# A change to a kernel

A Trainium2 kernel in raw Bass. Each change is traced through the code before it is run; then its result is given, and at the end why.

## The inputs

From the reference program:

~~~python
kernel_name = 'mk_conv_preact_d1_conv_nchw64_r2_933e22'
~~~

The reference program's inputs, by name, type and shape:

~~~text
x: float32 [4, 32, 128, 128]
L0_conv_qw: float32 [32, 32, 3, 3]
L0_conv_qb: float32 [32]
L0_conv_kw: float32 [32, 32, 3, 3]
L0_conv_kb: float32 [32]
L0_conv_vw: float32 [32, 32, 3, 3]
L0_conv_vb: float32 [32]
L0_conv_gq: float32 [128]
L0_conv_bq: float32 [128]
L0_conv_gk: float32 [128]
L0_conv_bk: float32 [128]
L0_conv_gv: float32 [128]
L0_conv_bv: float32 [128]
L0_conv_bias_table: float32 [225, 8]
L0_conv_proj_w: float32 [128, 128]
L0_conv_proj_b: float32 [128]
L0_conv_c1w: float32 [32, 32, 3, 3]
L0_conv_c1b: float32 [32]
L0_conv_c2w: float32 [32, 32, 3, 3]
L0_conv_c2b: float32 [32]
~~~

## The kernel

This version passes the check below. Parts that the changes do not touch are left out, as marked.

~~~python
from contextlib import ExitStack
import numpy as np
import concourse.bass as bass
from concourse import mybir
F32 = mybir.dt.float32
F16 = mybir.dt.float16
BF16 = mybir.dt.bfloat16
ALU = mybir.AluOpType
ACT = mybir.ActivationFunctionType
AX = mybir.AxisListType
P = 128
B, C, IMG = 4, 32, 128
WIN = 16
TS = WIN // 2
TOK = TS * TS
E = 4 * C
HEADS = 8
HD = E // HEADS
HP = HEADS // 2
NROW = IMG // WIN
NWIN = IMG // WIN
PAIRS = NROW * NWIN // 2
G = IMG // 2
NT = G * G
HROWS = WIN + 2
HALF = TS + 1
NPAIR = NWIN // 2
QKV = 3 * E
VW = 2 * HD + 1
GN_EPS = 1e-5
LN_EPS = 1e-5
SCALE = (C // HEADS) ** -0.5
XN_UP = 64.0
W_TOP = 16.0
F16_TOP = 60000.0
LN_BOUND = float(E) ** 0.5
GN_BOUND = float(IMG)
GQ, BQ, GK, BK, GV, BV, PB, C1B, EVEN, ODD, C2B, EVEN2, ODD2, WIN0, WIN1 = range(15)
NVEC = 15
T1R = 5
T1N = (G + 1) // T1R
T2R = 8
T2N = G // T2R
def conv_attention(nc, x_al, x_sh, wqkv, bqkv, bias_t, proj_t, vecs, w1, w2, ident, sel_mean, sel_ones, out):
    with ExitStack() as ctx:
        def sb(name, shape, dt=F32):
            return ctx.enter_context(nc.sbuf_tensor(name, shape, dt))
        def psum(name, shape, dt=F32):
            return ctx.enter_context(nc.psum_tensor(name, shape, dt))
        def sem(name):
            return ctx.enter_context(nc.semaphore(name))
        y_ps = [psum(f"y_ps{i}", [P, 512]) for i in range(2)]
        t_ps = psum("t_ps", [P, 2, 2, P])
        s_ps = psum("s_ps", [P, 2, 512])
        pt_ps = psum("pt_ps", [P, HP, P])
        o_bank = psum("o_bank", [P, 512])
        o_ps = o_bank[:, 0:HP * 2 * VW].rearrange("p (h w d) -> p h w d", h=HP, w=2)
        ox_ps = psum("ox_ps", [P, 512])
        vec = sb("vec", [P, NVEC])
        idf = sb("idf", [P, P])
        selm = sb("selm", [P, P])
        ones_f = sb("ones_f", [P, P])
        ones_b = sb("ones_b", [P, P], BF16)
        wst = sb("wst", [P, 4, QKV])
        w_hi = sb("w_hi", [P, 4, QKV], F16)
        w_lo = sb("w_lo", [P, 4, QKV], F16)
        bst = sb("bst", [P, QKV])
        b_parts = sb("b_parts", [P, QKV], BF16)
        b_tmp = sb("b_tmp", [P, QKV], BF16)
        biasS = sb("biasS", [P, 2, HP * TOK])
        projw = sb("projw", [P, P])
        projg = sb("projg", [P, P])
        w1s = sb("w1s", [P, 4, P])
        w2s = sb("w2s", [P, 4, P])
        w1_hi = sb("w1_hi", [P, 4, P], F16)
        w1_lo = sb("w1_lo", [P, 4, P], F16)
        w2_hi = sb("w2_hi", [P, 4, P], F16)
        w2_lo = sb("w2_lo", [P, 4, P], F16)
        A_VEC, A_PROJ, A_C1, A_C2 = 3, 11, 12, 13
        amax = sb("amax", [P, 14])
        amax_all = sb("amax_all", [P, 14])
        top = sb("top", [16, 1])
# ... lines 83 to 86 left out
        up = sb("up", [P, 2])
# ... lines 88 to 106 left out
        xr = sb("xr", [P, G, G])
# ... lines 108 to 117 left out
        ot = [sb(f"ot{i}", [P, 512]) for i in range(2)]
# ... lines 119 to 154 left out
        setup_pe = sem("setup_pe")
# ... lines 156 to 179 left out
        qkt_done = sem("qkt_done")
        scores_done = sem("scores_done")
        biased = sem("biased")
# ... lines 183 to 185 left out
        ptr_done = sem("ptr_done")
        pt_copied = sem("pt_copied")
# ... lines 188 to 191 left out
        ot_copied = sem("ot_copied")
        proj_done = sem("proj_done")
        xr_added = sem("xr_added")
# ... lines 195 to 204 left out
        ADD0 = 1
        HEAD = range(-5, 4)
        c_ps = [y_ps[0][:, :], y_ps[1][:, :], s_ps[:, 0, :], s_ps[:, 1, :]]
        def head(b, step, last=None):
            for i in HEAD:
                step(i, b * PAIRS, b * (PAIRS // 2), b * NROW, b * (NROW // 2), 0, b, last=last)
        def steps(e, b, step, followed):
            for i in range(HEAD.stop, PAIRS + 5):
                step(i, b * PAIRS, b * (PAIRS // 2), b * NROW, b * (NROW // 2), 0, b, followed)
        def rows_of(t, z):
            return t[:, :, z, 2 * TS * (1 - z):2 * TS * (TS + 1 - z)]
        def by_head(y):
            return y.rearrange("p (y h x) -> p h y x", y=2, h=HEADS)
        c1_in = {28: (0,), 29: (1,), 30: (2,), 31: (3,), 32: (4, 5), 33: (6, 7), 34: (8,), 35: (9,), 36: (10,)}
        t_bank = t_ps[:, :, :, :].rearrange("p t m n -> p (t m n)")
        c1_bank = [t_bank if t == 10 else c_ps[t % 2 if t < 4 else (t + 2) % 4] for t in range(T1N)]
        pt_bank = pt_ps[:, :, :].rearrange("p h n -> p (h n)")
        c2_bank = [c_ps[3], c_ps[2], pt_bank, o_bank[:, :], ox_ps[:, :], pt_bank, o_bank[:, :], ox_ps[:, :]]
        c2_in = {-5: (0,), -4: (1,), -3: (2,), -2: (3,), -1: (4,), 0: (5,), 1: (6,), 2: (7,)}
        result_in = {-4: (0,), -3: (1,), -2: (2,), -1: (3,), 0: (4,), 1: (5,), 2: (6,), 3: (7,)}
        start_in = {-2: 0, -1: 1, 2: 2, 3: 3}
        bias_in = {21: (0,), 23: (1,), 25: (2,), 27: (3,), 28: (4,), 29: (5,), 30: (6, 7)}
        stats_in = {22: (0,), 24: (1,), 26: (2,), 27: (3,), 28: (4, 5, 6, 7)}
        split_in = {11: (0,), 15: (1,), 19: (2,), 23: (3,), 27: (4,), 31: (5,), 33: (6,)}
        low_in = {32: (0, 1, 2, 3), 33: (4, 5), 35: (6, 7, 8)}
        RAW1 = 4
        BORDER1 = 10
        def images(image):
            for b in range(B):
                image(b, b < B - 1)
        def has(n):
            return 0 <= n < PAIRS
        block = ctx.enter_context(nc.Block())
        @block.sync
        def _(sp):
            def load(dst, src, done):
                sp.dma_start(dst[tuple(slice(None) for _ in dst.shape)], src).then_inc(done, 16)
            for dst, src in ((wst, wqkv), (vec, vecs), (idf, ident), (bst, bqkv), (ones_f, sel_ones),
                             (selm, sel_mean)):
                load(dst, src, loaded_qkv)
            def load_image(b):
                for k in range(4):
                    cols = slice(NT // 4 * k, NT // 4 * (k + 1))
                    sp.dma_start(xst[:, cols], x_al[b, :, cols]).then_inc(loaded_xst[k], 16)
            def row(b, r):
                if r >= 2:
                    sp.wait_ge(xn_done, b * NROW + r)
                else:
                    sp.wait_ge(xn_done, b * NROW + 1)
                sp.dma_start(xs[r % 2][:, :, :, :], x_sh[b, :, r, :].rearrange("p (m z t) -> p m z t", m=NPAIR, z=2)).then_inc(
                    loaded_xs[r % 2], 16)
            def image(b, followed):
# ... lines 257 to 279 left out
        def _(v):
            n = [0]
            def link(ins):
                n[0] += 1
                ins.then_inc(setup_dve, 1)
                v.wait_ge(setup_dve, n[0])
            v.memset(neg_half[:, :], -0.5).then_inc(xr_begun, 1)
            v.memset(wait_slot[:, :], 0.0).then_inc(xn_done, 1)
            v.memset(q_aff[:, :, :], 0.0)
            v.memset(xn_aff[:, :], 0.0).then_inc(xr_added, ADD0)
            v.memset(pbias[:, :], 0.0).then_inc(y_ready, 1)
            v.memset(up[:, :], 0.0).then_inc(stored, 16)
            v.memset(gm[:, :], 0.0)
            v.memset(w_up[:, :], 0.0)
            v.memset(y_up[:, :], 0.0)
            v.memset(ones_r[:, :], 1.0)
            def spread(n, lo, hi):
                v.wait_ge(spread_pe, 2 * n + 1)
                v.tensor_reduce(top[0:hi - lo, :], t_ps[0:hi - lo, 0, 0, :], AX.X, ALU.max).then_inc(topped, 1)
                v.wait_ge(topped, n + 1)
                v.tensor_scalar(top_diag[0:hi - lo, 0:hi - lo], idf[0:hi - lo, 0:hi - lo], top[0:hi - lo, 0:1], None,
                                ALU.mult).then_inc(amax_done, 1)
                v.wait_ge(spread_pe, 2 * n + 2)
                link(v.tensor_copy(amax_all[:, lo:hi], t_ps[:, 0, 0, 0:hi - lo]))
# ... lines 304 to 307 left out
            v.tensor_reduce(amax[:, A_VEC:A_PROJ], vec[:, 0:C1B + 1].unsqueeze(2), AX.X, ALU.max,
                            apply_absolute_value=True).then_inc(amax_done, 1)
            v.tensor_copy(ones_b[:, :], ones_f[:, :])
            spread(0, 0, A_PROJ)
# ... lines 312 to 320 left out
            def low_weights():
                for t in range(3):
                    cols = slice(E * t, E * (t + 1))
                    v.wait_ge(w_hi_done, t + 1)
                    v.scalar_tensor_tensor(w_lo[:, :, cols], wst[:, :, cols], sw[:, t:t + 1], w_hi[:, :, cols],
                                           ALU.mult, ALU.subtract).then_inc(weights_ready, 1)
            def qk_scales():
                for par in range(2):
                    v.tensor_scalar(q_aff[:, par, :], vec[:, GQ:BQ + 1], vec[:, EVEN + par:EVEN + par + 1], SCALE,
                                    ALU.mult, ALU.mult)
                    v.tensor_scalar(k_aff[:, par, :], vec[:, GK:BK + 1], vec[:, EVEN2 + par:EVEN2 + par + 1], None,
                                    ALU.mult)
                link(v.tensor_scalar(eps_y[:, :], eps_y[:, :], LN_EPS, None, ALU.mult))
            def largest():
                v.wait_ge(loaded_consts, 16 * 4)
                v.tensor_reduce(amax[:, A_PROJ:A_PROJ + 1], projw[:, :], AX.X, ALU.max, apply_absolute_value=True)
                v.tensor_reduce(amax[:, A_C1:A_C1 + 1], w1s[:, :, :], AX.XY, ALU.max, apply_absolute_value=True)
                v.tensor_reduce(amax[:, A_C2:A_C2 + 1], w2s[:, :, :], AX.XY, ALU.max, apply_absolute_value=True).then_inc(
                    amax_done, 1)
            def conv_scales():
                spread(1, A_PROJ, A_C2 + 1)
                a_vec = lambda k: amax_all[:, A_VEC + k:A_VEC + k + 1]
                v.tensor_scalar(wtop[:, :], amax_all[:, A_C1:A_C2 + 1], 1e-15, None, ALU.max)
                link(v.scalar_tensor_tensor(vb[:, 0:1], a_vec(GV), LN_BOUND, a_vec(BV), ALU.mult, ALU.add))
                v.reciprocal(w_up[:, :], wtop[:, :])
                link(v.scalar_tensor_tensor(vb[:, 1:2], amax_all[:, A_PROJ:A_PROJ + 1], float(E), vb[:, 0:1],
                                            ALU.mult, ALU.mult))
                v.tensor_scalar(w_up[:, :], w_up[:, :], W_TOP, None, ALU.mult)
                link(v.scalar_tensor_tensor(bound[:, 0:1], vb[:, 1:2], GN_BOUND, a_vec(PB), ALU.add, ALU.add))
                link(v.tensor_scalar(bound[:, 1:2], bound[:, 0:1], wtop[:, 0:1], 9.0 * C, ALU.mult, ALU.mult))
                link(v.tensor_scalar(bound[:, 1:2], bound[:, 1:2], a_vec(C1B), 1e-10, ALU.add, ALU.max))
                link(v.reciprocal(up[:, :], bound[:, :]))
                link(v.tensor_scalar(up[:, :], up[:, :], F16_TOP, None, ALU.mult))
                v.tensor_scalar(x_down[:, :], bound[:, 0:1], 1.0 / F16_TOP, None, ALU.mult)
                link(v.tensor_tensor(y_up[:, :], up[:, :], w_up[:, :], ALU.mult))
                link(v.reciprocal(y_down[:, :], y_up[:, :]))
                v.tensor_scalar(projg[:, :], projw[:, :], vec[:, GV:GV + 1], up[:, 0:1], ALU.mult, ALU.mult)
                v.wait_ge(setup_pe, 1)
                v.tensor_scalar(pbias[:, :], pt_ps[:, 0, 0:1], vec[:, PB:PB + 1], up[:, 0:1], ALU.add, ALU.mult).then_inc(
                    c_scales, 1)
                v.wait_ge(c_scales, 1)
            def low_conv_weights():
                for j, (w, hi, lo) in enumerate(((w1s, w1_hi, w1_lo), (w2s, w2_hi, w2_lo))):
                    v.wait_ge(c_hi_done, j + 1)
                    v.scalar_tensor_tensor(lo[:, :, :], w[:, :, :], w_up[:, j:j + 1], hi[:, :, :], ALU.mult,
                                           ALU.subtract).then_inc(c_scaled, 1)
            def stats(b, j):
                if j % 2 == 0:
                    v.wait_ge(loaded_xst[j // 2], 16 * b + 16)
                ins = v.bn_stats(gst[:, j, :], xst[:, 512 * j:512 * (j + 1)])
                if j == 7:
                    ins.then_inc(gn_chain, 1)
            def moments(b):
                v.wait_ge(gn_chain, b * 7 + 1)
                v.tensor_copy(wait_slot[:, :], vec[:, 0:1])
                v.bn_aggr(gmv[:, :], gst[:, :, :]).then_inc(gn_dve, 1)
            def mean_scale(b):
                v.wait_ge(gn_pe, b * 2 + 1)
                v.tensor_copy(gm[:, 0:1], t_ps[:, 0, 0, 0:1]).then_inc(gn_chain, 1)
                v.wait_ge(gn_chain, b * 7 + 2)
                v.tensor_tensor(gm[:, 1:2], gmv[:, 0:1], gm[:, 0:1], ALU.subtract).then_inc(gn_chain, 1)
                v.wait_ge(gn_chain, b * 7 + 3)
                v.scalar_tensor_tensor(gm[:, 2:3], gm[:, 1:2], gm[:, 1:2], gmv[:, 1:2], ALU.mult, ALU.add).then_inc(
                    gn_dve, 1)
            def variance(b):
                v.wait_ge(gn_pe, b * 2 + 2)
                v.tensor_scalar(gm[:, 3:4], t_ps[:, 0, 0, 0:1], GN_EPS, None, ALU.add).then_inc(gn_dve, 1)
            def row_scales(b):
                v.wait_ge(gn_pool, b + 1)
                v.tensor_scalar(xn_aff[:, 0:1], gm[:, 4:5], XN_UP, None, ALU.mult).then_inc(gn_chain, 1)
                v.wait_ge(gn_chain, b * 7 + 4)
                v.scalar_tensor_tensor(xn_aff[:, 1:2], gm[:, 0:1], -1.0, xn_aff[:, 0:1], ALU.mult, ALU.mult).then_inc(
                    xn_scales, 1)
            def start_scales(b):
                v.tensor_tensor(gm[:, 7:8], gm[:, 4:5], up[:, 0:1], ALU.mult).then_inc(gn_chain, 1)
                v.wait_ge(gn_chain, b * 7 + 5)
                v.tensor_tensor(gm[:, 5:6], gm[:, 0:1], gm[:, 7:8], ALU.mult).then_inc(gn_chain, 1)
                v.wait_ge(gn_chain, b * 7 + 6)
                v.tensor_tensor(gm[:, 6:7], pbias[:, :], gm[:, 5:6], ALU.subtract).then_inc(gn_chain, 1)
                v.wait_ge(gn_chain, b * 7 + 7)
            def row(r, r0):
                v.wait_ge(xn_raw, r0 + (r + 1))
                t = xnf[r % 2][:, :, :, :].rearrange("p m z (n t) -> p (m z n) t", t=2 * TS)
                v.memset(t[0:C, :, 0:2], 0.0)
                v.memset(t[3 * C:4 * C, :, 2 * TS - 2:2 * TS], 0.0).then_inc(xn_done, 1)
            def low(b, t):
                rows = slice(T1R * t, T1R * (t + 1))
                v.wait_ge(gelu_done, b * T1N + (t + 1))
                v.tensor_scalar(h_hi[:, rows, :], hst[t % 6][:, :, :], up[:, 1:2], None, ALU.mult).then_inc(
                    h_hi_done, 1)
                v.wait_ge(h_hi_done, b * T1N + (t + 1))
                v.scalar_tensor_tensor(h_lo[:, rows, :], hst[t % 6][:, :, :], up[:, 1:2], h_hi[:, rows, :],
                                       ALU.mult, ALU.subtract).then_inc(h_split, 1)
# ... lines 414 to 428 left out
            def step(i, p0, h0, r0, rr0, row0, b=None, followed=False, last=None):
# ... lines 430 to 436 left out
                if has(i + 5):
# ... lines 438 to 444 left out
                    v.wait_ge(ln_stats, p0 + (m + 1))
                    v.tensor_copy(wait_slot[:, :], vec[:, 0:1])
                    for t in range(3):
                        ins = v.bn_aggr(ln_mv[m % 2][:, t, :], ln_st[m % 2][:, t, :])
# ... lines 449 to 457 left out
                if has(i):
# ... lines 459 to 461 left out
                    v.tensor_tensor(sc[i % 4][:, :, :, :].rearrange("p (a h) k w -> p a (h k w)", a=2),
                                    s_ps[:, :, 0:256], biasS[:, :, :], ALU.add).then_inc(biased, 1)
                if has(i):
                    v.wait_ge(biased, p0 + (i + 1))
                    if i >= 2:
                        v.wait_ge(shifted, p0 + (i - 1))
                    v.tensor_reduce(mx[i % 2][:, :, :], sc[i % 4][:, :, :, :].rearrange("p h k w -> p h w k"), AX.X,
                                    ALU.max).then_inc(maxed, 1)
                if has(i - 2):
                    m = i - 2
                    v.wait_ge(ptr_done, p0 + (m + 1))
                    if m >= 2:
                        v.wait_ge(pv_done, p0 + (m - 1))
                    v.tensor_copy(pt[m % 2][:, :, :], pt_ps[:, :, :]).then_inc(pt_copied, 1)
                if i % 4 == 1 and 2 <= (i + 11) // 4 < NROW:
                    row((i + 11) // 4, r0)
                if has(i - 3):
# ... lines 479 to 484 left out
                    for par in range(2):
                        q = slice(64 * par, 64 * par + 64)
                        ins = v.tensor_tensor(
                            on[m % 4][q, :, :, :],
                            o_ps[q, :, :, HD * par:HD * (par + 1)].rearrange("p h w d -> p w h d"),
                            rs[m % 2][q, :, :].rearrange("p h w -> p w h").unsqueeze(3).to_broadcast(
                                [64, 2, HP, HD]),
                            ALU.mult)
                    ins.then_inc(normed, 1)
                if i % 4 == 0 and i >= 8:
                    r = (i - 8) // 4
                    v.wait_ge(proj_done, r0 + (r + 1))
                    if i == 8:
                        v.wait_ge(xr_begun, b * 4 + 5)
                    rows = xr[:, TS * r:TS * (r + 1), :].rearrange("p i (w j) -> p w i j", w=NWIN)
                    v.tensor_tensor(rows, rows, ox_ps[:, :].rearrange("p (w i j) -> p w i j", w=NWIN, i=TS),
                                    ALU.add).then_inc(xr_added, 1)
                if followed:
                    for j in stats_in.get(i, ()):
                        stats(b + 1, j)
                    if i == PAIRS - 4:
                        moments(b + 1)
                for t in low_in.get(i, ()):
                    low(b, t)
                if followed and i == PAIRS - 1:
                    row_scales(b + 1)
                    start_scales(b + 1)
            def sum_input(b, t):
                v.wait_ge(xf_biased, b * T2N + (t + 1))
                v.scalar_tensor_tensor(xf[t][:, :], xr[:, T2R * t:T2R * (t + 1), :].rearrange("p i j -> p (i j)"),
                                       x_down[:, 0:1], xf[t][:, :], ALU.mult, ALU.add).then_inc(xr_summed, 1)
            def result(b, t):
                v.wait_ge(c2_done, b * T2N + (t + 1))
                v.wait_ge(xr_summed, b * T2N + (t + 1))
                v.scalar_tensor_tensor(xf[t][:, :], c2_bank[t], y_down[:, 1:2], xf[t][:, :], ALU.mult,
                                       ALU.add).then_inc(y_ready, 1)
            def image(b, followed):
                steps(v, b, step, followed)
# ... lines 523 to 550 left out
        def _(pool):
# ... lines 552 to 569 left out
            def bias_link(ins):
                n[0] += 1
                ins.then_inc(bias_split, 1)
                pool.wait_ge(bias_split, n[0])
# ... lines 574 to 577 left out
            def inverse(b):
                pool.wait_ge(gn_dve, b * 3 + 3)
                pool.tensor_tensor(gm[:, 4:5], gm[:, 3:4], neg_half[:, 0:1], ALU.pow).then_inc(gn_pool, 1)
            def low(r, z, p0, r0, first=False):
                pool.wait_ge(xhi_done, (r0 + r) * 2 + z + 1)
                if r >= 2 or not first:
                    pool.wait_ge(conv_done, p0 + (4 * r - 4))
                pool.tensor_tensor(rows_of(x_lo[r % 2], z), rows_of(xnf[r % 2], z), rows_of(x_hi[r % 2], z),
                                   ALU.subtract).then_inc(xlo_done, 1)
            def split(b, r):
                pool.wait_ge(xr_hi_done, b * NROW + (r + 1))
                rows = slice(TS * r + 1, TS * (r + 1) + 1)
                pool.tensor_tensor(xr_lo[:, rows, 1:G + 1], xr[:, TS * r:TS * (r + 1), :], xr_hi[:, rows, 1:G + 1],
                                   ALU.subtract).then_inc(xr_split, 1)
            def step(i, p0, h0, r0, rr0, row0, b=None, followed=False, last=None):
                if has(i + 5):
                    m = i + 5
                    j = m % 2
                    pool.wait_ge(ln_moments, p0 + (m + 1))
                    if m >= 2:
                        pool.wait_ge(ln_v, p0 + (m - 1))
                    pool.tensor_tensor(ln_ve[j][:, :], ln_mv[j][:, :, 1], eps_y[:, :], ALU.add)
                    pool.tensor_scalar(ln_nm[j][:, :], ln_mv[j][:, :, 0], -1.0, None, ALU.mult).then_inc(
                        ln_var_eps, 1)
                    pool.wait_ge(ln_var_eps, p0 + (m + 1))
                    pool.tensor_tensor(ln_rs[j][:, :], ln_ve[j][:, :], neg_half[:, 0:3], ALU.pow).then_inc(
                        ln_pow, 1)
                    pool.wait_ge(ln_pow, p0 + (m + 1))
                    pool.tensor_tensor(ln_nr[j][:, :], ln_nm[j][:, :], ln_rs[j][:, :], ALU.mult).then_inc(
                        ln_scales, 1)
                    pool.tensor_tensor(ln_vs[j][:, 0, :], vec[:, WIN0:WIN1 + 1],
                                       ln_rs[j][:, 2:3].to_broadcast([P, 2]), ALU.mult)
                    pool.wait_ge(ln_scales, p0 + (m + 1))
                    pool.tensor_tensor(ln_vs[j][:, 1, :], vec[:, WIN0:WIN1 + 1],
                                       ln_nr[j][:, 2:3].to_broadcast([P, 2]), ALU.mult).then_inc(ln_v_scales, 1)
                if has(i):
                    pool.wait_ge(maxed, p0 + (i + 1))
                    pool.tensor_tensor(sc[i % 4][:, :, :, :], sc[i % 4][:, :, :, :],
                                       mx[i % 2][:, :, :].unsqueeze(2).to_broadcast([P, HP, TOK, 2]),
                                       ALU.subtract).then_inc(shifted, 1)
                if 2 <= (i + 8) // 4 < NROW:
                    for z in ((0,), (1,), (), ())[i % 4]:
                        low((i + 8) // 4, z, p0, r0)
                for r in split_in.get(i, ()):
                    split(b, r)
                if followed and i == PAIRS - 1:
                    inverse(b + 1)
                if followed and PAIRS + 1 <= i < PAIRS + 3:
                    for z in range(2):
                        low(i - PAIRS - 1, z, (b + 1) * PAIRS, (b + 1) * NROW)
            def image(b, followed):
                steps(pool, b, step, followed)
                split(b, NROW - 1)
                if followed:
                    head(b + 1, step, b)
# ... lines 633 to 639 left out
        def _(act):
# ... lines 641 to 645 left out
            act.wait_ge(zeroed, 2)
            def row(r, r0, rr0, first=False):
                act.wait_ge(loaded_xs[r % 2], (rr0 + (r // 2 + 1)) * 16)
                if not first:
                    act.wait_ge(xlo_done, (r0 + (r - 1)) * 2)
                act.activation(xnf[r % 2][:, :, :, :], xs[r % 2][:, :, :, :], ACT.Identity, scale=xn_aff[:, 0:1],
                               bias=xn_aff[:, 1:2]).then_inc(xn_raw, 1)
            def high(r, z, p0, r0, first=False):
                act.wait_ge(xn_done, r0 + (r + 1) + 1)
                if r >= 2 or not first:
                    act.wait_ge(conv_done, p0 + (4 * r - 4))
                act.activation(rows_of(x_hi[r % 2], z), rows_of(xnf[r % 2], z), ACT.Copy).then_inc(xhi_done, 1)
            def gelu(b, t, src, **scaled):
                act.activation(hst[t % 6][:, :, :], src, ACT.Gelu, **scaled).then_inc(gelu_done, 1)
            def c1_tile(t):
                return c1_bank[t][:, 0:T1R * (G + 1)].rearrange("p (i j) -> p i j", i=T1R)
            def c1_out(b, t):
                act.wait_ge(c1_done, b * T1N + (t + 1))
                if t >= 6:
                    act.wait_ge(h_split, b * T1N + (t - 5))
                gelu(b, t, c1_tile(t), scale=y_down[:, 0:1], bias=vec[:, C1B:C1B + 1])
            def split(b, r):
                act.wait_ge(xr_added, b * NROW + (r + 1) + ADD0)
                act.activation(xr_hi[:, TS * r + 1:TS * (r + 1) + 1, 1:G + 1], xr[:, TS * r:TS * (r + 1), :],
                               ACT.Copy).then_inc(xr_hi_done, 1)
            def start_xr(k):
                act.activation(xr[:, G // 4 * k:G // 4 * (k + 1), :].rearrange("p i j -> p (i j)"),
                               xst[:, NT // 4 * k:NT // 4 * (k + 1)],
                               ACT.Identity, scale=gm[:, 7:8], bias=gm[:, 6:7]).then_inc(xr_begun, 1)
            def step(i, p0, h0, r0, rr0, row0, b=None, followed=False, last=None):
                if i % 4 == 0 and i >= 8:
                    r = (i - 8) // 4
                    act.wait_ge(ot_done, p0 + (4 * r + 4))
                    if r >= 2:
                        act.wait_ge(proj_done, r0 + (r - 1))
                    for w in range(2):
                        for par in range(2):
                            ins = act.activation(
                                ot[r % 2][64 * par:64 * par + 64, :].rearrange("p (m w t) -> p m w t", w=2, t=TOK)[:, :, w, :],
                                ox_ps[64 * w:64 * w + 64, :].rearrange("p (m a t) -> p m a t", a=2, t=TOK)[:, :, par, :],
                                ACT.Copy)
                    ins.then_inc(ot_copied, 1)
                if i % 4 == 1 and 2 <= (i + 11) // 4 < NROW:
                    row((i + 11) // 4, r0, rr0)
                if 2 <= (i + 9) // 4 < NROW and (i + 1) % 4 < 2:
                    high((i + 9) // 4, (i + 1) % 4, p0, r0)
                if i % 2 == 0 and has(i + 2):
                    h = (i + 2) // 2
                    act.wait_ge(tr_done, p0 + (2 * h + 2))
                    if h >= 2:
                        act.wait_ge(scores_done, p0 + (2 * h - 2))
                    for par in range(2):
                        act.activation(q_m[h % 2][:, :, :, par, :], t_ps[:, 0, :, :].rearrange("p a (t w) -> p a w t", w=2),
                                       ACT.Identity, scale=q_aff[:, par, 0:1], bias=q_aff[:, par, 1:2])
                    for par in range(2):
                        ins = act.activation(k_m[h % 2][:, :, :, par, :],
                                             t_ps[:, 1, :, :].rearrange("p a (t w) -> p a w t", w=2), ACT.Identity,
                                             scale=k_aff[:, par, 0:1], bias=k_aff[:, par, 1:2])
                    ins.then_inc(qkt_done, 1)
                if has(i + 5):
                    m = i + 5
# ... lines 707 to 729 left out
                for t in c1_in.get(i, ()):
                    if t < RAW1:
                        act.wait_ge(c1_done, b * T1N + (t + 1))
                        act.activation(hst[t][:, :, :], c1_tile(t), ACT.Identity, scale=y_down[:, 0:1],
                                       bias=vec[:, C1B:C1B + 1]).then_inc(h_raw, 1)
                    else:
                        if t == RAW1:
# ... lines 737 to 753 left out
                if i in start_in:
                    if last is not None:
                        act.wait_ge(xr_split, last * NROW + NROW)
                        act.wait_ge(xr_summed, last * T2N + 2 * (start_in[i] + 1))
                    act.wait_ge(gn_chain, b * 7 + 7)
                    start_xr(start_in[i])
            def biased_input(b, t):
                if t == 0:
                    act.wait_ge(xf_loaded, b * (T2N * 16) + T2N * 16)
                act.activation(xf[t][:, :], xf[t][:, :], ACT.Identity, bias=vec[:, C2B:C2B + 1]).then_inc(xf_biased, 1)
            def image(b, followed):
                steps(act, b, step, followed)
                for t in range(11, T1N):
                    c1_out(b, t)
                act.activation(wait_exp[:, :], vec[:, 0:1], ACT.Exp)
                if followed:
                    head(b + 1, step, b)
# ... lines 771 to 773 left out
            for r in range(2):
                for z in range(2):
                    high(r, z, 0, 0, first=True)
            act.activation(wait_exp[:, :], vec[:, 0:1], ACT.Exp)
            act.wait_ge(c_scales, 1)
            for j, (w, hi) in enumerate(((w1s, w1_hi), (w2s, w2_hi))):
# ... lines 780 to 783 left out
        def _(pe):
            def spread(n, lo, hi):
                pe.wait_ge(amax_done, 2 * n + 1)
                pe.transpose(t_ps[0:hi - lo, 0, 0, :], amax[:, lo:hi], idf[:, :]).then_inc(spread_pe, 1)
                pe.wait_ge(amax_done, 2 * n + 2)
                pe.matmul(t_ps[:, 0, 0, 0:hi - lo], ones_r[0:hi - lo, :], top_diag[0:hi - lo, 0:hi - lo], start=True,
                          stop=True).then_inc(spread_pe, 1)
            def mean_of_proj():
                pe.wait_ge(loaded_consts, 16 * 4)
                pe.matmul(pt_ps[:, 0, 0:1], projw[:, :], vec[:, BV:BV + 1], start=True, stop=True).then_inc(setup_pe, 1)
            def mean_of_phases(b, n, of):
                pe.wait_ge(gn_dve, b * 3 + n)
                pe.matmul(t_ps[:, 0, 0, 0:1], selm[:, :], of, start=True, stop=True).then_inc(gn_pe, 1)
            def c1(b, t):
                if t == 0:
                    pe.wait_ge(c_scaled, 2)
                pe.wait_ge(xr_split, b * NROW + min((T1R * (t + 1) - 1) // TS, NROW - 1) + 1)
                if t < 2:
                    pe.wait_ge(ln_v, b * PAIRS + PAIRS - 1 + t)
                elif t < RAW1:
                    pe.wait_ge(h_raw, b * RAW1 + (t - 1))
                elif t < 6:
                    pe.wait_ge(biased, b * PAIRS + PAIRS)
                elif t < 8:
                    pe.wait_ge(h_raw, b * RAW1 + (t - 3))
                elif t == 10:
                    if b < B - 1:
                        pe.wait_ge(gn_dve, (b + 1) * 3 + 3)
                    else:
                        pe.wait_ge(qkt_done, (b + 1) * (PAIRS // 2))
                else:
                    pe.wait_ge(gelu_done, b * T1N + (t - 3))
                for a in range(4):
                    ay, ax = a // 2, a % 2
                    for n, (ww, xx) in enumerate(((w1_hi, xr_hi), (w1_hi, xr_lo), (w1_lo, xr_hi))):
                        ins = pe.matmul(c1_bank[t][:, 0:T1R * (G + 1)], ww[:, a, :],
                                        xx[:, T1R * t + ay:T1R * (t + 1) + ay, ax:ax + G + 1],
                                        start=(a == 0 and n == 0), stop=(a == 3 and n == 2))
                ins.then_inc(c1_done, 1)
            def by_feature(m, p0, r0, last=None):
                if has(m):
                    pe.wait_ge(normed, p0 + (m + 1))
                    if m % 4 == 0:
                        pe.wait_ge(xr_added, r0 + m // 4 + ADD0)
                    pe.transpose(ox_ps[:, P * (m % 4):P * (m % 4 + 1)], on[m % 4][:, :, :, :].rearrange(
                        "p w h d -> p (w h d)"), idf[:, :]).then_inc(ot_done, 1)
            def step(i, p0, h0, r0, rr0, row0, b=None, followed=False, last=None):
                if has(i + 5):
                    m = i + 5
                    r, s = m // 4, m % 4
                    if s == 0:
                        pe.wait_ge(xlo_done, (r0 + (r + 1)) * 2)
                    if m >= 2:
                        pe.wait_ge(ln_v, p0 + (m - 1))
                    elif last is not None:
                        pe.wait_ge(gelu_done, last * T1N + (7, 12)[m])
                    y = y_ps[m % 2][:, 0:QKV]
                    pe.matmul(y, ones_b[0:96, :], b_parts[0:96, :], start=True, stop=False)
                    for a in range(4):
                        cols = {0: slice(0, E // 2), 3: slice(E // 2, E)}.get(a, slice(0, E))
# ... lines 844 to 858 left out
                if has(i + 3):
                    m = i + 3
                    pe.wait_ge(ln_qk, p0 + (m + 1))
                    if m % 2 == 0 and m >= 2:
                        pe.wait_ge(qkt_done, h0 + m // 2)
                    if m == 0 and last is not None:
                        pe.wait_ge(gelu_done, last * T1N + 11)
                    for t in range(2):
                        ins = pe.transpose(t_ps[:, t, m % 2, :], qk_n[m % 2][:, t, :], idf[:, :])
                    ins.then_inc(tr_done, 1)
                if has(i):
                    h = i // 2
                    pe.wait_ge(qkt_done, h0 + (h + 1))
                    if i == 0 and last is not None:
                        pe.wait_ge(y_ready, last * T2N + 2 + 1)
                    if i >= 1:
                        pe.wait_ge(biased, p0 + i)
                    for w in range(2):
                        for half in range(2):
                            rows = slice(64 * half, 64 * half + 64)
                            out = s_ps[:, half, 0:256].rearrange("p (h k w) -> p h k w", h=2, w=2)
                            ins = pe.matmul(out[:, :, :, w],
                                            q_m[h % 2][rows, i % 2, w, :, :].rearrange("p a t -> p (a t)"),
                                            k_m[h % 2][rows, i % 2, w, :, :], start=True, stop=True)
                    ins.then_inc(scores_done, 1)
                if has(i - 2):
                    m = i - 2
                    pe.wait_ge(exped, p0 + (m + 1))
                    if m == 0 and last is not None:
                        pe.wait_ge(y_ready, last * T2N + 6 + 1)
                    if m >= 1:
                        pe.wait_ge(pt_copied, p0 + m)
                    for g in range(HP):
                        ins = pe.transpose(pt_ps[:, g, :], sc[m % 4][:, g, :, :].rearrange("p k w -> p (k w)"),
                                           idf[:, :])
                    ins.then_inc(ptr_done, 1)
                if has(i - 3):
                    m = i - 3
                    pe.wait_ge(pt_copied, p0 + (m + 1))
                    if m == 0 and last is not None:
                        pe.wait_ge(y_ready, last * T2N + 7 + 1)
                    if m >= 1:
                        pe.wait_ge(normed, p0 + m)
                    for g in range(HP):
                        ins = pe.matmul(o_ps[:, g, :, :].rearrange("p w d -> p (w d)"), pt[m % 2][:, g, :],
                                        v_bd[m % 8][:, g, :, :].rearrange("p w d -> p (w d)"),
                                        start=True, stop=True)
                    ins.then_inc(pv_done, 1)
                if i % 4 == 0 and i >= 8:
                    r = (i - 8) // 4
                    pe.wait_ge(ot_copied, r0 + (r + 1))
                    pe.matmul(ox_ps[:, :], projg[:, :], ot[r % 2][:, :], start=True, stop=True).then_inc(
                        proj_done, 1)
                if i == PAIRS + 4:
                    for t in c1_in[i]:
                        c1(b, t)
                if i == 5 and b > 0:
                    pe.wait_ge(y_ready, (b - 1) * T2N + T2N + 1)
                if i % 4 == 1:
                    by_feature(i - 5, p0, r0)
                if i % 4 > 0:
                    by_feature(i - 4, p0, r0)
                if followed and i == PAIRS - 3:
                    pe.wait_ge(qkt_done, h0 + PAIRS // 2)
                    mean_of_phases(b + 1, 1, gmv[:, 0:1])
                if followed and i == PAIRS - 2:
                    mean_of_phases(b + 1, 2, gm[:, 2:3])
            def c2(b, t):
                if t == 0:
                    pe.wait_ge(h_border, b * 2 + 1)
                if T2R * (t + 1) + 1 > T1R * BORDER1:
                    pe.wait_ge(h_border, b * 2 + 2)
                if t < 2:
                    pe.wait_ge(gelu_done, b * T1N + (10, 13)[t])
                elif t == 2:
                    pe.wait_ge(pt_copied, b * PAIRS + PAIRS)
                elif t == 3:
                    pe.wait_ge(normed, b * PAIRS + PAIRS)
                elif t == 4:
                    pe.wait_ge(xr_added, b * NROW + NROW + ADD0)
                else:
                    pe.wait_ge(y_ready, b * T2N + (t - 2) + 1)
                for a in range(4):
                    ay, ax = a // 2, a % 2
                    for n, (ww, hh) in enumerate(((w2_hi, h_hi), (w2_hi, h_lo), (w2_lo, h_hi))):
                        ins = pe.matmul(c2_bank[t], ww[:, a, :],
                                        hh[:, T2R * t + ay:T2R * (t + 1) + ay, ax:ax + G],
                                        start=(a == 0 and n == 0), stop=(a == 3 and n == 2))
                ins.then_inc(c2_done, 1)
            def image(b, followed):
                steps(pe, b, step, followed)
                if followed:
                    head(b + 1, step, b)
                else:
                    c1(b, 11)
                    c1(b, 12)
                    for t in range(T2N):
                        c2(b, t)
# ... lines 957 to 968 left out
def _phases(n):
    p = np.arange(P)
    return p // (2 * C), p // C % 2, p % C
def _group_weights(w, e_out, shift):
    py, px, ci = _phases(P)
    oy, ox, co = e_out
    wp = np.zeros((P, 4, len(co)), w.dtype)
    for a in range(4):
        ky = (2 * (a // 2) + shift[0] * py[:, None] + shift[1] * oy[None, :] + shift[2]) + 0 * co[None, :]
        kx = (2 * (a % 2) + shift[0] * px[:, None] + shift[1] * ox[None, :] + shift[2]) + 0 * co[None, :]
        ok = (ky >= 0) & (ky < 3) & (kx >= 0) & (kx < 3)
        k, m = np.nonzero(ok)
        wp[k, a, m] = w[co[m], ci[k], ky[k, m], kx[k, m]]
    return wp
def _row_weights(w, e_out):
    col, ci = np.divmod(np.arange(P), C)
    oy, ox, co = e_out
    wp = np.zeros((P, 4, len(co)), w.dtype)
    for a in range(4):
        ky = a - oy[None, :] + 0 * ci[:, None]
        kx = col[:, None] - ox[None, :]
        k, m = np.nonzero((ky >= 0) & (ky < 3) & (kx >= 0) & (kx < 3))
        wp[k, a, m] = w[co[m], ci[k], ky[k, m], kx[k, m]]
    return wp
def kernel(**inputs):
    import concourse.bacc as _bacc
    from concourse.bass_utils import run_bass_kernel_spmd as _run
    arrays, outputs = _lay_out(inputs)
    nc = _bacc.Bacc("TRN2", target_bir_lowering=False, num_devices=1)
    args = {n: nc.dram_tensor(f"in_{n}_dram", a.shape, mybir.dt.from_np(a.dtype), kind="ExternalInput").ap()
            for n, a in arrays.items()}
    out = nc.dram_tensor("out_0_dram", (B, P, NT), F32, kind="ExternalOutput").ap()
    conv_attention(nc, out=out, **args)
    r = _run(nc, [{f"in_{n}_dram": a for n, a in arrays.items()}], core_ids=[0])
    y = r.results[0]["out_0_dram"].reshape(B, 2, 2, C, G, G)
    return np.ascontiguousarray(y.transpose(0, 3, 4, 1, 5, 2)).reshape(B, C, IMG, IMG)
def _lay_out(inputs):
# ... lines 1006 to 1016 left out
    hd, py, c4, px = np.unravel_index(e, (HEADS, 2, HD // 4, 2))
    f_nat = (hd * (HD // 4) + c4) * 4 + py * 2 + px
    py, hd, c4, px = np.unravel_index(e, (2, HEADS, HD // 4, 2))
# ... lines 1020 to 1022 left out
    r_v = np.concatenate([f_nat[HD * (2 * hp + par):HD * (2 * hp + par + 1)] for par in range(2) for hp in order])
    e_ph = _phases(P)
    e_m = e_ph[2] * 4 + e_ph[0] * 2 + e_ph[1]
    wqkv = np.concatenate([_row_weights(g["qw"], e_qk), _row_weights(g["kw"], e_qk), _row_weights(g["vw"], e_v)],
                          axis=2)
    bqkv = np.concatenate([g["qb"][e_qk[2]], g["kb"][e_qk[2]], g["vb"][e_v[2]]])
    bqkv = np.ascontiguousarray(np.broadcast_to(bqkv, (P, QKV)))
    w1 = _group_weights(g["c1w"], e_ph, (1, 1, -1))
    w2 = _group_weights(g["c2w"], e_ph, (-1, -1, 1))
    pos = np.stack(np.meshgrid(np.arange(TS), np.arange(TS), indexing="ij")).reshape(2, -1)
    rel = pos[:, :, None] - pos[:, None, :] + TS - 1
    full = g["bias_table"][rel[0] * (2 * TS - 1) + rel[1]]
    bias_t = np.stack([full[:, :, [2 * hp + par for hp in order]] for par in range(2)])
    bias_t = bias_t.transpose(0, 1, 3, 2)[..., None]
    bias_t = np.broadcast_to(bias_t, (2, TOK, HP, TOK, 2))
    bias_t = np.ascontiguousarray(bias_t).reshape(P, 2, HP * TOK)
    proj_t = np.ascontiguousarray(g["proj_w"][e_m][:, r_v].T)
    even = (e // HD % 2 == 0).astype(np.float32)
    even2 = (e // (2 * HD) % 2 == 0).astype(np.float32)
    first = (np.arange(P) % 2 == 0).astype(np.float32)
    vecs = np.stack([g["gq"][f_nat], g["bq"][f_nat], g["gk"][f_nat], g["bk"][f_nat], g["gv"][r_v], g["bv"][r_v],
                     g["proj_b"][e_m], g["c1b"][e_ph[2]], even, 1 - even, g["c2b"][e_ph[2]], even2, 1 - even2, first, 1 - first], axis=1)
    ident = np.eye(P, dtype=np.float32)
    sel_mean = (e[:, None] % C == e[None, :] % C).astype(np.float32) / 4
    sel_ones = np.zeros((P, P), np.float32)
    sel_ones[[0, 32, 64]] = 1.0
    arrays = dict(x_al=x_al, x_sh=x_sh, wqkv=wqkv, bqkv=bqkv, bias_t=bias_t, proj_t=proj_t, vecs=vecs,
                  w1=w1, w2=w2, ident=ident, sel_mean=sel_mean, sel_ones=sel_ones)
    return {k: np.ascontiguousarray(v) for k, v in arrays.items()}, None
~~~

## The check

Each version is built for the chip and then run in the instruction-level simulator with its race detector on. The run must end, and the outputs must be finite and agree with the reference within bounds. A version can fail by a data race, a semaphore race, a deadlock, NaN or inf, wrong values, a read of memory that it has not written, or a refusal by the build. The simulator fills memory that was never written with NaN and refuses most reads of bytes that still belong to an earlier tile. The race detector takes semaphore waits and drains, with what follows from them, as order. Queue order serves between TensorE's matmuls and transposes, except in the row-tile case below; on another engine it does not order a compute instruction's write after an earlier compute instruction's read, whatever the distance. It also counts as data races, when nothing orders them, two engines on one PSUM bank and 32-partition quadrant, reads included; two matmuls from different row tiles of one tiling mode into one bank and quadrant; and two Pool instructions in which different Q7 cores both read or both write the same 16 partitions, the cores being counted from each operand's start partition. A wait on an engine's compute instruction covers its earlier compute instructions. Most reads of SBUF or PSUM bytes last written under another tensor's name are refused, padding included.

## Change 1, to the kernel above

~~~diff
--- before.py
+++ after.py
@@ -35,8 +35,8 @@
 F16_TOP = 60000.0
 LN_BOUND = float(E) ** 0.5
 GN_BOUND = float(IMG)
-GQ, BQ, GK, BK, GV, BV, PB, C1B, EVEN, ODD, C2B, EVEN2, ODD2, WIN0, WIN1 = range(15)
-NVEC = 15
+GQ, BQ, GK, BK, GV, BV, PB, C1B, EVEN, ODD, C2B, EVEN2, ODD2, WIN0, WIN1, GVP, GVP1, BVP, BVP1 = range(19)
+NVEC = 19
 T1R = 5
 T1N = (G + 1) // T1R
 T2R = 8
@@ -68,8 +68,8 @@
         b_parts = sb("b_parts", [P, QKV], BF16)
         b_tmp = sb("b_tmp", [P, QKV], BF16)
         biasS = sb("biasS", [P, 2, HP * TOK])
-        projw = sb("projw", [P, P])
-        projg = sb("projg", [P, P])
+        projw = sb("projw", [P, 2, P])
+        projg = sb("projg", [P, 2, P])
         w1s = sb("w1s", [P, 4, P])
         w2s = sb("w2s", [P, 4, P])
         w1_hi = sb("w1_hi", [P, 4, P], F16)
@@ -220,6 +220,8 @@
         c1_bank = [t_bank if t == 10 else c_ps[t % 2 if t < 4 else (t + 2) % 4] for t in range(T1N)]
         pt_bank = pt_ps[:, :, :].rearrange("p h n -> p (h n)")
         c2_bank = [c_ps[3], c_ps[2], pt_bank, o_bank[:, :], ox_ps[:, :], pt_bank, o_bank[:, :], ox_ps[:, :]]
+        proj_bank = [[s_ps[:, w, 256:512] for w in range(2)] for r in range(6)]
+        proj_bank += [[ox_ps[:, 0:256], t_bank[:, 0:256]], [ox_ps[:, 0:256], pt_bank[:, 0:256]]]
         c2_in = {-5: (0,), -4: (1,), -3: (2,), -2: (3,), -1: (4,), 0: (5,), 1: (6,), 2: (7,)}
         result_in = {-4: (0,), -3: (1,), -2: (2,), -1: (3,), 0: (4,), 1: (5,), 2: (6,), 3: (7,)}
         start_in = {-2: 0, -1: 1, 2: 2, 3: 3}
@@ -333,7 +335,7 @@
                 link(v.tensor_scalar(eps_y[:, :], eps_y[:, :], LN_EPS, None, ALU.mult))
             def largest():
                 v.wait_ge(loaded_consts, 16 * 4)
-                v.tensor_reduce(amax[:, A_PROJ:A_PROJ + 1], projw[:, :], AX.X, ALU.max, apply_absolute_value=True)
+                v.tensor_reduce(amax[:, A_PROJ:A_PROJ + 1], projw[:, :, :], AX.XY, ALU.max, apply_absolute_value=True)
                 v.tensor_reduce(amax[:, A_C1:A_C1 + 1], w1s[:, :, :], AX.XY, ALU.max, apply_absolute_value=True)
                 v.tensor_reduce(amax[:, A_C2:A_C2 + 1], w2s[:, :, :], AX.XY, ALU.max, apply_absolute_value=True).then_inc(
                     amax_done, 1)
@@ -354,7 +356,9 @@
                 v.tensor_scalar(x_down[:, :], bound[:, 0:1], 1.0 / F16_TOP, None, ALU.mult)
                 link(v.tensor_tensor(y_up[:, :], up[:, :], w_up[:, :], ALU.mult))
                 link(v.reciprocal(y_down[:, :], y_up[:, :]))
-                v.tensor_scalar(projg[:, :], projw[:, :], vec[:, GV:GV + 1], up[:, 0:1], ALU.mult, ALU.mult)
+                for par in range(2):
+                    v.tensor_scalar(projg[:, par, :], projw[:, par, :], vec[:, GVP + par:GVP + par + 1], up[:, 0:1],
+                                    ALU.mult, ALU.mult)
                 v.wait_ge(setup_pe, 1)
                 v.tensor_scalar(pbias[:, :], pt_ps[:, 0, 0:1], vec[:, PB:PB + 1], up[:, 0:1], ALU.add, ALU.mult).then_inc(
                     c_scales, 1)
@@ -496,9 +500,15 @@
                     v.wait_ge(proj_done, r0 + (r + 1))
                     if i == 8:
                         v.wait_ge(xr_begun, b * 4 + 5)
-                    rows = xr[:, TS * r:TS * (r + 1), :].rearrange("p i (w j) -> p w i j", w=NWIN)
-                    v.tensor_tensor(rows, rows, ox_ps[:, :].rearrange("p (w i j) -> p w i j", w=NWIN, i=TS),
-                                    ALU.add).then_inc(xr_added, 1)
+                    rows = xr[:, TS * r:TS * (r + 1), :].rearrange("p i (m w j) -> p w (i m) j", w=2, j=TS)
+                    if r < 6:
+                        v.tensor_tensor(rows, rows, s_ps[:, :, 256:512].rearrange("p w (n j) -> p w n j", j=TS),
+                                        ALU.add).then_inc(xr_added, 1)
+                    else:
+                        for w in range(2):
+                            ins = v.tensor_tensor(rows[:, w, :, :], rows[:, w, :, :],
+                                                  proj_bank[r][w].rearrange("p (n j) -> p n j", j=TS), ALU.add)
+                        ins.then_inc(xr_added, 1)
                 if followed:
                     for j in stats_in.get(i, ()):
                         stats(b + 1, j)
@@ -678,13 +688,7 @@
                     act.wait_ge(ot_done, p0 + (4 * r + 4))
                     if r >= 2:
                         act.wait_ge(proj_done, r0 + (r - 1))
-                    for w in range(2):
-                        for par in range(2):
-                            ins = act.activation(
-                                ot[r % 2][64 * par:64 * par + 64, :].rearrange("p (m w t) -> p m w t", w=2, t=TOK)[:, :, w, :],
-                                ox_ps[64 * w:64 * w + 64, :].rearrange("p (m a t) -> p m a t", a=2, t=TOK)[:, :, par, :],
-                                ACT.Copy)
-                    ins.then_inc(ot_copied, 1)
+                    act.activation(ot[r % 2][:, :], ox_ps[:, :], ACT.Copy).then_inc(ot_copied, 1)
                 if i % 4 == 1 and 2 <= (i + 11) // 4 < NROW:
                     row((i + 11) // 4, r0, rr0)
                 if 2 <= (i + 9) // 4 < NROW and (i + 1) % 4 < 2:
@@ -790,7 +794,10 @@
                           stop=True).then_inc(spread_pe, 1)
             def mean_of_proj():
                 pe.wait_ge(loaded_consts, 16 * 4)
-                pe.matmul(pt_ps[:, 0, 0:1], projw[:, :], vec[:, BV:BV + 1], start=True, stop=True).then_inc(setup_pe, 1)
+                for par in range(2):
+                    ins = pe.matmul(pt_ps[:, 0, 0:1], projw[0:64, par, :], vec[0:64, BVP + par:BVP + par + 1],
+                                    start=par == 0, stop=par == 1)
+                ins.then_inc(setup_pe, 1)
             def mean_of_phases(b, n, of):
                 pe.wait_ge(gn_dve, b * 3 + n)
                 pe.matmul(t_ps[:, 0, 0, 0:1], selm[:, :], of, start=True, stop=True).then_inc(gn_pe, 1)
@@ -823,8 +830,10 @@
             def by_feature(m, p0, r0, last=None):
                 if has(m):
                     pe.wait_ge(normed, p0 + (m + 1))
-                    if m % 4 == 0:
+                    if m == PAIRS - 4:
                         pe.wait_ge(xr_added, r0 + m // 4 + ADD0)
+                    elif m % 4 == 0 and m >= 4:
+                        pe.wait_ge(ot_copied, r0 + m // 4)
                     pe.transpose(ox_ps[:, P * (m % 4):P * (m % 4 + 1)], on[m % 4][:, :, :, :].rearrange(
                         "p w h d -> p (w h d)"), idf[:, :]).then_inc(ot_done, 1)
             def step(i, p0, h0, r0, rr0, row0, b=None, followed=False, last=None):
@@ -907,17 +916,29 @@
                 if i % 4 == 0 and i >= 8:
                     r = (i - 8) // 4
                     pe.wait_ge(ot_copied, r0 + (r + 1))
-                    pe.matmul(ox_ps[:, :], projg[:, :], ot[r % 2][:, :], start=True, stop=True).then_inc(
-                        proj_done, 1)
+                    if 1 <= r < 6:
+                        pe.wait_ge(xr_added, r0 + r + ADD0)
+                    if r == 6:
+                        pe.wait_ge(qkt_done, h0 + PAIRS // 2)
+                    if r == 7:
+                        pe.wait_ge(pt_copied, p0 + PAIRS)
+                    for par in range(2):
+                        for w in range(2):
+                            half = slice(64 * w, 64 * w + 64)
+                            ins = pe.matmul(proj_bank[r][w].rearrange("p (i m j) -> p i m j", i=TS, m=NPAIR),
+                                            projg[half, par, :],
+                                            ot[r % 2][half, :].rearrange("p (m a i j) -> p a i m j", m=NPAIR, a=2, i=TS)[
+                                                :, par, :, :, :], start=par == 0, stop=par == 1)
+                    ins.then_inc(proj_done, 1)
                 if i == PAIRS + 4:
                     for t in c1_in[i]:
                         c1(b, t)
-                if i == 5 and b > 0:
+                if i == 4 and b > 0:
                     pe.wait_ge(y_ready, (b - 1) * T2N + T2N + 1)
-                if i % 4 == 1:
+                if i != PAIRS:
+                    by_feature(i - 4, p0, r0)
+                if i == PAIRS + 1:
                     by_feature(i - 5, p0, r0)
-                if i % 4 > 0:
-                    by_feature(i - 4, p0, r0)
                 if followed and i == PAIRS - 3:
                     pe.wait_ge(qkt_done, h0 + PAIRS // 2)
                     mean_of_phases(b + 1, 1, gmv[:, 0:1])
@@ -931,7 +952,7 @@
                 if t < 2:
                     pe.wait_ge(gelu_done, b * T1N + (10, 13)[t])
                 elif t == 2:
-                    pe.wait_ge(pt_copied, b * PAIRS + PAIRS)
+                    pe.wait_ge(xr_added, b * NROW + NROW + ADD0)
                 elif t == 3:
                     pe.wait_ge(normed, b * PAIRS + PAIRS)
                 elif t == 4:
@@ -1036,12 +1057,15 @@
     bias_t = bias_t.transpose(0, 1, 3, 2)[..., None]
     bias_t = np.broadcast_to(bias_t, (2, TOK, HP, TOK, 2))
     bias_t = np.ascontiguousarray(bias_t).reshape(P, 2, HP * TOK)
-    proj_t = np.ascontiguousarray(g["proj_w"][e_m][:, r_v].T)
+    proj_t = g["proj_w"][e_m][:, r_v].T.reshape(2, 64, P)
+    proj_t = np.ascontiguousarray(np.concatenate([proj_t, proj_t], axis=1).transpose(1, 0, 2))
+    by_par = [np.tile(g[n][r_v].reshape(2, 64), 2) for n in ("gv", "bv")]
     even = (e // HD % 2 == 0).astype(np.float32)
     even2 = (e // (2 * HD) % 2 == 0).astype(np.float32)
     first = (np.arange(P) % 2 == 0).astype(np.float32)
     vecs = np.stack([g["gq"][f_nat], g["bq"][f_nat], g["gk"][f_nat], g["bk"][f_nat], g["gv"][r_v], g["bv"][r_v],
-                     g["proj_b"][e_m], g["c1b"][e_ph[2]], even, 1 - even, g["c2b"][e_ph[2]], even2, 1 - even2, first, 1 - first], axis=1)
+                     g["proj_b"][e_m], g["c1b"][e_ph[2]], even, 1 - even, g["c2b"][e_ph[2]], even2, 1 - even2, first, 1 - first,
+                     *by_par[0], *by_par[1]], axis=1)
     ident = np.eye(P, dtype=np.float32)
     sel_mean = (e[:, None] % C == e[None, :] % C).astype(np.float32) / 4
     sel_ones = np.zeros((P, P), np.float32)
~~~

### Trace

1. The hunks, in order.
 - Constants: four new `vec` columns, 15 to 18 (`GVP`, `GVP1`, `BVP`, `BVP1`); `NVEC` becomes 19.
 - `projw`, `projg` become `[P, 2, P]`.
 - `proj_bank`: rows 0 to 5 use `s_ps[:, w, 256:512]`; row 6 uses `ox_ps` and `t_bank`; row 7 uses `ox_ps` and `pt_bank`.
 - `largest`: the reduction becomes `AX.XY` over `projw`.
 - `conv_scales`: two scalings fill `projg`.
 - Vector `step`: the `xr` add reads the new banks.
 - ACT `step`: one whole copy `ox_ps` to `ot` replaces four.
 - `mean_of_proj`: two accumulating matmuls.
 - `by_feature`: `xr_added` is awaited only for m = 28; m = 4, 8, ..., 24 wait on `ot_copied`.
 - PE `step`: four projection matmuls, new waits, and a new order of features.
 - `c2` t = 2 waits on `xr_added`.
 - `_lay_out`: doubled `proj_t` and four more vectors.

2. Do the new constants have a writer? `vecs` gains `*by_par[0], *by_par[1]`, four columns, so 15 + 4 = 19 matches `NVEC`, and `vec` is loaded whole. `proj_t` is reshaped (2, 64, P), doubled to (2, 128, P) and transposed to (128, 2, P), the shape of `projw`. Its load is in lines left out; a whole-tensor load fits. `amax[:, A_VEC:A_PROJ]` still takes columns 0 to 7. SBUF grows by about 1 KiB per partition; no total can be formed.

3. `mean_of_proj`: both matmuls use partitions 0:64, one row tile, one output column, start then stop. The sum over par and 64 rows equals the old sum over 128 rows. The vector engine reads after `setup_pe` reaches 1, put on the last matmul. This closes.

4. Values of the projection. The transpose puts (w, h, d) on the partitions of `ox_ps` and (par, t) along each block of 128 columns. A straight copy therefore leaves row half w in `ot` partitions 64w to 64w+63. For each w the two par matmuls read `projg[half, par, :]` and the par columns, and accumulate. The output order (i, m, j) agrees with `rows`, "p w (i m) j": in `xr` the i step is 64 and the m step 16 with 4 values of m, so the two merge. The arithmetic is right, and the moving pattern has three free dims: i step 8, m step 128, j step 1.

5. Row tiles. Rows 0:64 write bank `s_ps[:, 0]` and rows 64:128 write bank `s_ps[:, 1]`. The scores matmuls also put half 0 in bank 0 and half 1 in bank 1, so each bank sees one row tile of these 64-row matmuls. Between the par 0 and par 1 matmuls of one bank there is only the other bank's matmul, so no `first_mm` clears the group. The Trainium skill's PSUM page says that `first_mm` clears bits and not data, so later scores leave columns 256:512 intact. This part holds.

6. Is the projection's write into `s_ps` ordered against the vector engine's reading of scores from the same banks? Take i = 8, image 0, p0 = r0 = 0. On PE, in order: scores of pair 8 into `s_ps[:, half, 0:256]` with `scores_done`; pair 6 transposes after `exped` 7 and `pt_copied` 6; pair 5 values after `pt_copied` 6 and `normed` 5; then `pe.wait_ge(ot_copied, r0 + (r + 1))`, value 1; then the four matmuls into `s_ps[:, w, 256:512]`.
 On the vector engine, step 8 reads `s_ps[:, :, 0:256]` to make `biased` 9.
 Which wait of PE reaches `biased` 9? The vector engine makes `pt_copied` = j - 1 and `normed` = j - 2 in step j. So `pt_copied` 6 comes from step 7, and `normed` 5 from step 7 too; both precede the read of step 8. `exped` 7 belongs to pair 6.
 `ot_copied` 1 is ACT's instruction at the top of its step 8. It waits on `ot_done` 4, the transpose of pair 3, behind `normed` 4. ACT's earlier work (partly left out) would need to wait on the vector engine's `biased` 9 or on a later instruction of that engine to help, which its printed waits before step 8 do not do. For r = 0 there is no `xr_added` wait.
 So PE may write columns 256:512 of a bank while the vector engine reads columns 0:256 of it, in all four quadrants.

7. Does disjointness of columns save it? No. A bank is 2 KiB, 512 fp32, and `s_ps[:, w, :]` is exactly one bank. The Trainium skill's PSUM page says collisions are by bank and quadrant, not by address, and that disjoint columns of one bank still collide. The check counts the same pair as a data race.

8. The opposite direction: the `xr` add at the end of vector step 8 reads `s_ps[:, :, 256:512]`. PE step 9 writes scores of pair 9 after `pe.wait_ge(biased, p0 + i)`, value 9. The vector engine gives `biased` 9 early in step 8, ahead of its `xr` add, which comes after `maxed`, `pt_copied`, `normed` and the `proj_done` wait. PE awaits `xr_added` of row 0 only at i = 12 (`if 1 <= r < 6`). So scores 9 and the `xr` add of row 0 are unordered in the same two banks. That is a second race, repeated at i = 12 to 28.

9. Feature order at the tail, i = 32 and 33. At i = 32 no feature is transposed, and row 6 is projected into `ox_ps[:, 0:256]` and `t_bank`. At i = 33 `by_feature(29)` comes first: `normed` 30, no other wait since 29 % 4 is 1. It writes `ox_ps` columns 128:256. `normed` 30 comes from vector step 32 ahead of that step's `xr` add of row 6, which reads those columns. Only the next call, `by_feature(28)`, waits on `xr_added` 8. So `ox_ps[:, 128:256]` can be overwritten before it is read: a race on bytes as well.

10. Deadlock? `by_feature(4)` at i = 8 follows the projection, which already awaited `ot_copied` 1; that copy needs features 0 to 3, issued at i = 4 to 7. `by_feature(28)` needs row 6 added, which needs `proj_done` 7 from i = 32. Row 7 at i = 36 needs features 28 to 31, issued at i = 33 to 35, and `pt_copied` 32. No cycle shows.

11. Row 7 in `pt_bank` and `ox_ps`: `c2` t = 2 now waits on `xr_added` for all rows, and t = 4 waits likewise. Row 6 in `t_bank`: `c1` t = 10 waits on `xr_split` for row 7, which follows its add. These reuses are ordered.

12. Weighing. The build is expected to accept the operands and no hang shows. The first fault met is at i = 8 of image 0: the projection against the biased read in the `s_ps` banks, then the `xr` add against scores 9, then the `ox_ps` overwrite at i = 33. None depends on an unseen value line. The forecast is a data race, in the form of a PSUM bank conflict.

Verdict before the run: it fails with a data race (chance of passing: 4 in 100).

### Result

The version failed with a data race.

~~~text
PsumBankConflict: PSUM bank conflict (core 0): PE WRITE(s_ps) and the earlier DVE READ(s_ps) both use PSUM bank 3, partitions 0-31, and nothing orders them: the earlier instruction is DVE instruction #223 and engine PE is only synchronized with DVE instructions through #215.
Prior Instruction I-610 : DVE TensorTensor wait:S[ptr_done]>=5 out=[dt.float32@sc0_set:[[512, 128], [1, 512]]] in=[dt.float32@s_ps_set:[[1024, 128], [512, 2], [1, 256]], dt.float32@biasS_set:[[512, 128], [1, 512]]] op=AluOpType.add  update:S[biased]++1
Current Instruction I-8934 :  PE Matmult wait:S[ot_copied]>=1 out=[dt.float32@s_ps_set+256:[[1024, 128], [1, 256]]] in=[dt.float32@ot0_set:[[512, 64], [8, 8], [128, 4], [1, 8]], dt.float32@projg_set:[[256, 64], [1, 128]]] start_tensor_calc=True stop_tensor_calc=False tile_size=(64, 128) tile_position=(0, 0) 
~~~

## Trying a fix

Step 6 found this: the message's PE write at `s_ps` offset 256, behind `ot_copied` 1, is row 0's projection; DVE instruction #223 is pair 8's `biased` add, while PE knows DVE through #215. The patch also mends steps 8 and 9, and guards row 6's `t_bank`.

~~~diff
--- before.py
+++ after.py
@@ -883,4 +883,6 @@
                     if i >= 1:
                         pe.wait_ge(biased, p0 + i)
+                    if i % 4 == 1 and i >= 9:
+                        pe.wait_ge(xr_added, r0 + (i - 5) // 4 + ADD0)
                     for w in range(2):
                         for half in range(2):
@@ -917,8 +919,10 @@
                     r = (i - 8) // 4
                     pe.wait_ge(ot_copied, r0 + (r + 1))
-                    if 1 <= r < 6:
-                        pe.wait_ge(xr_added, r0 + r + ADD0)
+                    if r < 6:
+                        pe.wait_ge(biased, p0 + i + 1)
                     if r == 6:
                         pe.wait_ge(qkt_done, h0 + PAIRS // 2)
+                        if followed:
+                            pe.wait_ge(gn_dve, (b + 1) * 3 + 3)
                     if r == 7:
                         pe.wait_ge(pt_copied, p0 + PAIRS)
@@ -936,8 +940,8 @@
                 if i == 4 and b > 0:
                     pe.wait_ge(y_ready, (b - 1) * T2N + T2N + 1)
+                if i == PAIRS + 1:
+                    by_feature(i - 5, p0, r0)
                 if i != PAIRS:
                     by_feature(i - 4, p0, r0)
-                if i == PAIRS + 1:
-                    by_feature(i - 5, p0, r0)
                 if followed and i == PAIRS - 3:
                     pe.wait_ge(qkt_done, h0 + PAIRS // 2)
~~~

Rows 0 to 5 now follow the same step's score read, and scores 9, 13, ..., 29 follow `xr_added` 1 to 6 plus `ADD0`. Feature 28's wait now precedes feature 29. The `gn_dve` wait covers the next image's variance read of `t_ps`, whose place is not printed. Every awaited add needs only PE work issued earlier, so no cycle shows. No space is added; unprinted waits, such as those guarding `on`, remain the main risk. Chance of passing: 85 in 100.

The patched version passed the check.

The run confirms that the patch closes the reported race and that no hidden fault follows in the check; the patched version was not run on a chip. It cures the fault and keeps the new banks, giving up the overlap of scores 9, 13, ..., 29 with the preceding row's add. No run tested a hunk alone. The `gn_dve` wait guesses at left-out lines and may be redundant.

## Why change 1 failed

The rule is in the message and on the Trainium skill's PSUM page: two engines collide by bank and quadrant, disjoint columns included. Before the change the projection went to `ox_ps`, a different bank from the scores, so these two accesses needed no order between them.

A run on a chip can go wrong: the page measured `PSUM_COLLISION` and wrong reads for overlapping accesses of this kind. This kernel on a chip: not run.

The trace in hindsight. The forecast was right, by the true cause. Step 6 decided it, with step 7 for the bank rule. Step 6 leaned on partly left-out ACT lines, and the message's #215 settles that doubt.

Step 11 is false in one clause: "`c1` t = 10 waits on `xr_split` for row 7". `(T1R * (t + 1) - 1) // TS` is 54 // 8 = 6, so the wait is count 7, which is row 6. Since `t_bank` holds only row 6's projection, the closing still stands for its reuse by `c1`. The step does not check row 6's write against the earlier variance read of `t_ps`, whose place is not printed.

The second faults of steps 8 and 9 recount correctly but no run shows them. The patched version has neither: `xr_added` is awaited before scores 9, 13, ..., 29, and `by_feature(28)` now precedes `by_feature(29)`.

To carry over. When an output moves into unused columns of a PSUM bank that another engine reads or writes, find what orders each new access, the write and its later read, against the other engines' accesses to that bank, in both directions, by bank and quadrant, not by column.
